# A change to a kernel

A Trainium2 kernel in raw Bass. Each change is traced through the code before it is run; then its result is given, and at the end why.

## The inputs

From the reference program:

~~~python
kernel_name = 'mk_conv_attn_hybrid_d2_conv_nchw512_r4_dbc99f'
~~~

The reference program's inputs, by name, type and shape:

~~~text
x: float32 [16, 128, 28, 28]
L0_conv_dw_w: float32 [128, 1, 3, 3]
L0_conv_dw_b: float32 [128]
L0_conv_bn1_g: float32 [128]
L0_conv_bn1_b: float32 [128]
L0_conv_bn1_m: float32 [128]
L0_conv_bn1_v: float32 [128]
L0_conv_pw_w: float32 [128, 128, 1, 1]
L0_conv_pw_b: float32 [128]
L0_conv_bn2_g: float32 [128]
L0_conv_bn2_b: float32 [128]
L0_conv_bn2_m: float32 [128]
L0_conv_bn2_v: float32 [128]
L1_attn_Wq: float32 [128, 128]
L1_attn_Wk: float32 [128, 128]
L1_attn_Wv: float32 [128, 128]
L1_ffn_Wr: float32 [128, 8]
L1_ffn_W1: float32 [8, 128, 512]
L1_ffn_b1: float32 [8, 512]
L1_ffn_W2: float32 [8, 512, 128]
L1_ffn_b2: float32 [8, 128]
~~~

## The kernel

This version passes the check below. Parts that the changes do not touch are left out, as marked.

~~~python
from contextlib import ExitStack
import concourse.bass as bass
from concourse import mybir
F32 = mybir.dt.float32
F16 = mybir.dt.float16
BF16 = mybir.dt.bfloat16
I32 = mybir.dt.int32
U32 = mybir.dt.uint32
ALU = mybir.AluOpType
ACT = mybir.ActivationFunctionType
AX = mybir.AxisListType
P = 128
IMAGES, SIDE = 16, 28
L = SIDE * SIDE
HALF = L // 2
TOKENS = IMAGES * L
TT, NT = 112, 7
PAD = SIDE + 2
TAPS = 9
PARTS, GROUP_CHANNELS = 4, 32
PLANE = PAD * PAD
EPS = 1e-5
BELOW_QK = 0.25 - 2.0 ** -26
GROUP = 4
DW_THRESH, PW_THRESH = 4.0, 0.001
V_THRESH = 0.3
E, HID = 8, 512
FC = HID // P
WSCALE = 64.0
TILE = 256
REGION = TOKENS + TILE
TILES = (2 * TOKENS + E * (TILE - 1)) // TILE
LEAST_TILES = 2 * TOKENS // TILE
XROWS = E * REGION + (TILES - LEAST_TILES + 1) * TILE
ROW = 2 * P + 6
SKIP = 1.0e6
MAXT = TOKENS // TILE + 1
BANK = 512
DEEP = 4
# ... lines 40 to 46 stand in the diff
SUM_DEEP, SUM_AHEAD = 4, 2
# ... lines 48 to 57 stand in the diff
WEIGHTS_AT = {1: (0, 1, 2, 3), 2: (4, 5), 3: (6, 7)}
FIRST_WEIGHTS = 4
HIGH_AT = {2: (0, 1, 2, 3), 3: (4, 5), 4: (6, 7)}
HIGH_OF = {n: k for k, ns in HIGH_AT.items() for n in ns}
LOADS_AT = {0: (0, 1, 2, 3), 1: (4, 5), 2: (6, 7)}
SPARE_AT = 4
CHANNEL_PARAMETERS = ("dw_b", "pw_b", "bn1_g", "bn1_b", "bn1_m", "bn1_v", "bn2_g", "bn2_b", "bn2_m", "bn2_v")
GN = 2 * NT
LOGITS = NT * P
NORMS = 2 * NT + 1
STEPS = IMAGES + 3
OVER_FIRST = (IMAGES * L - 2 * E * HID) // L
assert max(WEIGHTS_AT) < OVER_FIRST + 3 < 10
LOOP_FROM, LOOP_TO = 10, IMAGES - 2
SUM_PARTS = 7
DVE_STEPS = {"x": 4, "norm": 7, "z": 15}
def build(nc, a, out):
    xs16 = nc.dram_tensor("dispatched_rows", (XROWS, ROW), F16, kind="Internal").ap()
    xs = xs16.bitcast(U32)
    ys = nc.dram_tensor("expert_rows", (2 * TOKENS, P), F32, kind="Internal").ap()
    planes = nc.dram_tensor("conv_planes", (2, 2, P, PLANE), F16, kind="Internal").ap()
    x_img = a["x"].rearrange("b c h w -> b c (h w)")
    out_img = out.rearrange("b c h w -> b c (h w)")
    with ExitStack() as ctx:
        def sb(name, shape, dt):
            return ctx.enter_context(nc.sbuf_tensor(name, shape, dt))
        def sem(name):
            return ctx.enter_context(nc.semaphore(name))
        psum = [ctx.enter_context(nc.psum_tensor(f"pair_{n}", [P, 2 * BANK], F32)) for n in "abcd"]
        pa, pb, pc, pd = psum
        ident = sb("ident", [P, P], F32)
        ident16 = sb("ident16", [P, P], F16)
        group_avg = sb("group_avg", [P, P], F32)
        before = sb("before", [P, P], BF16)
        table_warm = sb("table_warm", [P, 1], F32)
        ones = sb("ones", [P, P], BF16)
        causal = sb("causal", [P, TT], BF16)
        w_t = sb("w_t", [P, 4, P], F32)
        chan = sb("chan", [P, 10], F32)
        dw_w = sb("dw_w", [P, PARTS, TAPS], F32)
        dw64 = sb("dw64", [P, PARTS, TAPS], F32)
        dw16 = sb("dw16", [P, PARTS, TAPS], F16)
        same = sb("same", [P, GROUP_CHANNELS], F32)
        bn = sb("bn", [P, 2, 8], F32)
        wr = sb("wr", [P, E], F32)
        wr_c = sb("wr_c", [P, E], F32)
        avg_all = sb("avg_all", [P, P], F32)
        w1 = sb("w1", [P, 2, E * HID], F16)
        w2 = sb("w2", [P, 2, E * HID], F16)
        b2 = sb("b2", [P, E * P], F16)
        b2_tmp = sb("b2_tmp", [1, 2, E * P], F16)
        two_rows = sb("two_rows", [P, P], F16)
        below_qk = sb("below_qk", [P, 1], F32)
        xb_x1 = sb("xb_x1", [P, 4 * L], F32)
        xb = xb_x1[:, 0:2 * L].rearrange("p (u l) -> p u l", u=2)
        x1 = xb_x1[:, 2 * L:4 * L].rearrange("p (u l) -> p u l", u=2)
        pad_words = PLANE + PARTS * PLANE
        conv_y = sb("conv_y", [P, pad_words + 3 * L], F32)
        plane = conv_y[:, 0:PLANE].bitcast(F16).rearrange("p (n c) -> p n c", n=2)
        padx = plane.rearrange("p n (h w) -> p n h w", h=PAD)
        stacked = conv_y[:, PLANE:pad_words].bitcast(F16).rearrange("p (u g c) -> p u g c", u=2, g=PARTS)
        stacked_rows = stacked.rearrange("p u g (h w) -> p u g h w", h=PAD)
        xn64 = conv_y[:, pad_words:pad_words + L]
        h1 = conv_y[:, pad_words + L:pad_words + 2 * L]
        h2 = conv_y[:, pad_words + 2 * L:pad_words + 3 * L]
        gs = sb("gs", [P, 32], F32)
        gst = sb("gst", [P, 12], F32)
        pw_masked = sb("pw_masked", [P, P], F32)
        st = sb("st", [TT, 2 * NT * 6], F32)
        ln = sb("ln", [TT, 5, 2 * NT], F32)
        var = sb("var", [P, NORMS], F32)
        root = sb("root", [P, NORMS], F32)
        newt = sb("newt", [P, 2, NORMS], F32)
        rstd = sb("rstd", [P, NORMS], F32)
        shift = sb("shift", [P, NORMS], F32)
        p1_area = sb("p1_area", [P, FETCHED * 2 * NT * P], F32)
        taken = [0]
        def part(words):
            taken[0] += words
            assert taken[0] <= FETCHED * 2 * NT * P, taken
# ... lines 138 to 147 left out
        t2_all = sb("t2_all", [P, IMAGES * L], F32)
        staged = t2_all[:, IMAGES * L - 2 * E * HID:IMAGES * L].rearrange("p (n e h) -> p n e h", n=2, e=E)
# ... lines 150 to 192 left out
        S = {n: sem(n) for n in (
# ... lines 194 to 201 left out
            "t2t_ready", "logit_read", "xn2_ready", "hi_ready", "lo_ready", "chosen_ready", "rank_ready", "rank_read",
# ... lines 203 to 214 left out
        PAIRS = IMAGES // 2
        def some(value):
            return not (isinstance(value, int) and value <= 0)
        class Step:
            def __init__(self, k, j, u, held=False):
                self.k, self.j, self.u, self.held = k, j, u, held
            def image(self, d):
                if isinstance(self.k, int) and not 0 <= self.k - d < IMAGES:
                    return None
                if isinstance(self.k, int) and self.held != (d == 4 and self.k - d >= HELD):
# ... lines 225 to 238 left out
        def weights_of(step):
            return WEIGHTS_AT.get(step.k, ()) if isinstance(step.k, int) else ()
        def table(engine, entries, t, count, most):
            if isinstance(t, int):
# ... lines 243 to 256 left out
        def _(sp):
# ... lines 258 to 302 left out
            def body(step):
# ... lines 304 to 306 left out
                if step.image(3):
                    i, _, u = step.image(3)
                    sp.wait_ge(S["t2_ready"], i + 1)
                    if isinstance(i, int) and i == OVER_FIRST:
                        sp.wait_ge(S["w_lo_ready"], 2 * E)
                    sp.dma_start(t2_all[:, bass.ds(i * L, L)], t2[:, u, :]).then_inc(S[f"t2_kept_{u}"], 16)
                    if not isinstance(i, int) or i + 2 < IMAGES:
# ... lines 314 to 317 left out
                if step.image(0) and (not isinstance(step.k, int) or step.k + 2 < IMAGES):
# ... lines 319 to 324 left out
                if isinstance(step.k, int):
# ... lines 326 to 351 left out
            y_img = ys.rearrange("(b p r) d -> b p (r d)", b=IMAGES, p=TT)
# ... lines 353 to 363 left out
            for t in range(AHEAD, TILES):
                if PADS_AT <= t < PADS_AT + E:
                    place_pad(t - PADS_AT)
# ... lines 367 to 382 left out
            for i in range(EARLY_IMAGES, IMAGES):
                load_y(i)
        @block.gpsimd
        def _(pool):
# ... lines 387 to 470 left out
            for t in range(TILES):
                for i in range(HELD, IMAGES):
                    at = HELD_AT[i - HELD] + 8
# ... lines 474 to 479 left out
        def _(pe):
# ... lines 481 to 513 left out
                    gate(f"stacked_{u}", 64 * j + 64)
                for tap in range(first, end):
                    ky, kx = tap // 3, tap % 3
                    for h in range(2):
                        for g in range(PARTS):
                            last = T.matmul(pa[g * GROUP_CHANNELS:(g + 1) * GROUP_CHANNELS, h * BANK:h * BANK + HALF], tap_w[:, g, tap, :],
                                            stacked_rows[:, u, g, ky + 14 * h:ky + 14 * h + 14, kx:kx + SIDE],
                                            start=(tap == 0), stop=(tap == TAPS - 1), tile_position=(0, g * GROUP_CHANNELS))
                if end == TAPS:
                    last.then_inc(S["conv_ready"], 1)
            def pointwise(step, i):
                if len(weights_of(step)) == 2:
                    pe.wait_ge(S["w_centred"], weights_of(step)[-1] + 1)
                if step.image(4):
                    pe.wait_ge(S["xn2_ready"], i - 2)
                pe.wait_ge(S["pwm_ready"], i + 1)
                pe.wait_ge(S["h1_ready"], i + 1)
                for h in range(2):
                    last = T.matmul(pd[:, h * BANK:h * BANK + HALF], pw_masked[:], h1[:, h * HALF:(h + 1) * HALF], start=True, stop=True)
                last.then_inc(S["pw_ready"], 1)
            def turn_x1(step, i, u):
                if isinstance(i, int) and i == 0:
                    pe.wait_ge(S["w_centred"], FIRST_WEIGHTS)
                if some(i):
                    pe.wait_ge(S["sq_ready"], i)
                pe.wait_ge(S["x1_ready"], i + 1)
                for t in range(NT):
                    last = T.transpose(pb[0:TT, t * P:(t + 1) * P], x1[:, u, t * TT:(t + 1) * TT], ident[:])
                last.then_inc(S["t1_ready"], 1)
            def turn_xn(i):
                pe.wait_ge(S["xn1_ready"], i + 1)
                for t in range(NT):
                    last = T.transpose(pb[:, t * P:t * P + TT], xn[:, t, :], ident[0:TT, 0:TT])
                last.then_inc(S["xnt_ready"], 1)
            def project(pair, w, ready):
                for c0, c1 in ((0, BANK), (BANK, L)):
                    last = T.matmul(pair[:, c0:c1], w_t[:, w, :], xt[:, c0:c1], start=True, stop=True)
                last.then_inc(S[ready], 1)
            def queries(step, i):
                if step.image(4):
                    pe.wait_ge(S["rank_read"], i - 1)
                pe.wait_ge(S["xt_ready"], i + 1)
                project(pb, 0, "q_ready")
            def keys(step, i):
                if step.image(1):
                    pe.wait_ge(S["h1_ready"], i + 2)
                project(pa, 1, "k_ready")
            def values(i):
                if some(i):
                    pe.wait_ge(S["t2_ready"], i)
                pe.wait_ge(S["xt_ready"], i + 1)
                for t in range(NT):
                    last = T.matmul(pc[0:TT, t * P:(t + 1) * P], xt[:, t * TT:(t + 1) * TT], w_t[:, 2, :], start=True, stop=True)
                last.then_inc(S["v_ready"], 1)
            def scores(step, i, ts):
                for t in ts:
                    width = L - t * TT
                    if t == 0:
                        pe.wait_ge(S["sk_ready"], i + 1)
                        pe.wait_ge(S["sq_ready"], i + 1)
                    if t == 1:
                        pe.wait_ge(S["sv_ready"], i + 1)
                        if step.image(0):
                            pe.wait_ge(S["gvar_ready"], i + 4)
                    if 2 <= t < 6:
                        pe.wait_ge(S["seen_ready"], i * NT + t - 1)
                    if t == 6:
                        pe.wait_ge(S["seen_ready"], i * NT + t)
                    for c0 in range(0, width, BANK):
                        c1 = min(c0 + BANK, width)
                        last = T.matmul(score_pair(t)[0:TT, c0:c1], sk[:, t * TT:(t + 1) * TT], sq[:, t * TT + c0:t * TT + c1], start=True, stop=True)
                    last.then_inc(S["score_ready"], 1)
            def attend(i):
                pe.wait_ge(S["tri_ready"], i + 1)
                pe.wait_ge(S["sv_ready"], i + 1)
                for h in range(2):
                    tiles = [t for t in range(NT) if t * TT < (h + 1) * HALF]
                    for t in tiles:
                        l0 = max(t * TT, h * HALF)
                        last = T.matmul(pc[:, h * BANK + l0 - h * HALF:h * BANK + HALF], sv[:, t * P:(t + 1) * P],
                                        seen[:, t * L + l0:t * L + (h + 1) * HALF], start=(t == 0), stop=(t == tiles[-1]))
                last.then_inc(S["att_ready"], 1)
            def turn_t2(i, u):
                pe.wait_ge(S["h2_ready"], min(i + 3, IMAGES) if isinstance(i, int) else i + 3)
                pe.wait_ge(S["t2_ready"], i + 1)
                for t in range(NT):
                    T.transpose(pd[0:TT, t * P:(t + 1) * P], t2[:, u, t * TT:(t + 1) * TT], ident[:])
            def logits(u):
                for t in range(NT):
                    last = T.matmul(pd[0:TT, LOGITS + t * E:LOGITS + (t + 1) * E], t2[:, u, t * TT:(t + 1) * TT], wr_c[:], start=True, stop=True)
                last.then_inc(S["t2t_ready"], 1)
            def rank(i, pair):
                pe.wait_ge(S["chosen_ready"], i + 1)
                T.matmul(pair[:, 0:(NT + 1) * E], before[0:TT, :], chosen[:, :], start=True, stop=False)
                for t in range(NT):
                    n_after = NT - t
                    last = T.matmul(pair[:, (t + 1) * E:(NT + 1) * E].rearrange("p (t e) -> p t e", e=E), ones[0:TT, :],
                                    chosen[:, t * E:(t + 1) * E].rearrange("p (k e) -> p k e", k=1).broadcast_to([TT, n_after, E]),
                                    start=False, stop=(t == NT - 1))
                last.then_inc(S["rank_ready"], 1)
            def body(step):
                norm, cnv, add, att, moe = (step.image(d) for d in range(5))
                if norm:
                    if isinstance(step.k, int) and step.k == 2:
                        pe.wait_ge(S["w_centred"], FIRST_WEIGHTS)
                    group_mean(norm[0])
                if isinstance(step.k, int) and step.k == 0:
                    turn_weights()
                if moe:
                    turn_t2(moe[0], moe[2])
                    logits(moe[2])
                if att:
                    scores(step, att[0], (0, 1))
                if add:
                    turn_x1(step, add[0], add[2])
                if att:
                    scores(step, att[0], (2, 3, 4, 5))
                if cnv:
                    conv(step, *cnv, 0, 2)
                if att:
                    scores(step, att[0], (6,))
                if cnv:
                    conv(step, *cnv, 2, 7)
                if att:
                    attend(att[0])
                if len(weights_of(step)) == 2:
                    weight_means(weights_of(step), step.k)
                if add:
                    turn_xn(add[0])
                if cnv:
                    conv(step, *cnv, 7, 9)
                if len(weights_of(step)) == 4:
                    weight_means(weights_of(step)[:2], step.k)
                if add:
                    values(add[0])
                if moe:
                    rank(moe[0], pb)
                if add:
                    keys(step, add[0])
                if cnv:
                    pointwise(step, cnv[0])
                if len(weights_of(step)) == 4:
                    weight_means(weights_of(step)[2:], step.k)
                if add:
                    queries(step, add[0])
            steps(pe, body)
            def held_t2(i):
                pe.wait_ge(S["h2_ready"], IMAGES)
                pe.wait_ge(S["rank_read"], i)
                pe.wait_ge(S["xn2_ready"], i)
                pe.wait_ge(S["t2_ready"], i + 1)
                for t in range(NT):
                    T.transpose(pa[0:TT, t * P:(t + 1) * P], t2[:, i % 2, t * TT:(t + 1) * TT], ident[:])
                for t in range(NT):
                    last = T.matmul(pa[0:TT, LOGITS + t * E:LOGITS + (t + 1) * E], t2[:, i % 2, t * TT:(t + 1) * TT], wr_c[:], start=True, stop=True)
                last.then_inc(S["t2t_ready"], 1)
            pe.wait_ge(S["tables_early"], 1)
            pe.wait_ge(S["b2_moved"], 32)
            pe.wait_ge(S["w_lo_ready"], 2 * E)
            pe.wait_ge(S["rank_read"], HELD)
            pe.wait_ge(S["xn2_ready"], HELD)
            def hidden(t):
                w0 = experts[t] * HID
                hp, slot = (pb, pc)[t % 2], t % DEEP
                if some(2 * (t - 1)):
                    pe.wait_ge(S["g_ready"], 2 * (t - 1))
# ... lines 680 to 707 left out
            pe.wait_ge(S["t2_ready"], IMAGES)
            hidden(1)
            for t in range(TILES):
                for i in range(HELD, IMAGES):
                    if t == HELD_AT[i - HELD]:
                        held_t2(i)
                    if t == HELD_AT[i - HELD] + 8:
                        pe.wait_ge(S["xn2_ready"], i + 1)
# ... lines 716 to 728 left out
            for i in range(IMAGES):
                turn_sum(i)
        @block.scalar
        def _(act):
# ... lines 733 to 747 left out
            def high_plane(i):
                if some(16 * i):
                    act.wait_ge(S["plane_out"], 16 * i)
                elif isinstance(i, int):
# ... lines 752 to 755 left out
            def first_relu(i):
                if isinstance(i, int) and i == 0:
# ... lines 758 to 791 left out
            def high_rows(i, j, u):
                if some(16 * 2 * NT * j):
                    act.wait_ge(S[f"sent_{u}"], 16 * 2 * NT * j)
                act.wait_ge(S["xn2_ready"], i + 1)
# ... lines 796 to 804 left out
            def body(step):
# ... lines 806 to 821 left out
                if isinstance(step.k, int) and step.k == 0:
# ... lines 823 to 827 left out
                if moe:
                    if some(moe[0]):
                        act.wait_ge(S["lo_ready"], moe[0])
                    norm_rows(xf, pd, NT, range(NT), "xn2_ready", P - 1)
                    high_rows(*moe)
                for n in HIGH_AT.get(step.k, ()) if isinstance(step.k, int) else ():
# ... lines 834 to 864 left out
            for t in range(TILES):
                for i in range(HELD, IMAGES):
                    at = HELD_AT[i - HELD]
# ... lines 868 to 872 left out
                    if at + 4 <= t < at + 8:
                        norm_rows(xf, pa, NT, range(2 * (t - at - 4), min(2 * (t - at - 3), NT)), "xn2_ready", P - 1)
# ... lines 875 to 882 left out
            for i in range(IMAGES):
                act.wait_ge(S["o_ready"], i + 1)
                act.dma_start(out_img[i], o[:, i % SUM_DEEP, :]).then_inc(S[f"out_{i % SUM_DEEP}"], 16)
            for u in range(SUM_DEEP):
                act.wait_ge(S[f"out_{u}"], 16 * IMAGES // SUM_DEEP)
        @block.vector
        def _(dve):
# ... lines 890 to 1081 left out
            def body(step):
                norm, cnv, add, att, moe = (step.image(d) for d in range(5))
                following = step.image(-1) if not isinstance(step.k, int) or step.k + 1 < IMAGES else None
# ... lines 1085 to 1099 left out
                if isinstance(step.k, int) and step.k == 0:
# ... lines 1101 to 1115 left out
                if isinstance(step.k, int) and step.k == 1:
# ... lines 1117 to 1122 left out
                for n in HIGH_AT.get(step.k, ()) if isinstance(step.k, int) else ():
# ... lines 1124 to 1134 left out
                if isinstance(step.k, int) and step.k == EARLY_IMAGES + 3:
                    keep_early()
                if isinstance(step.k, int) and step.k == EARLY_IMAGES + 4:
# ... lines 1138 to 1246 left out
            for t in range(TILES):
                for i in range(HELD, IMAGES):
                    at, step = HELD_AT[i - HELD], held_step(i)
# ... lines 1250 to 1263 left out
                if LATE_TABLES_AT <= t < LATE_TABLES_AT + LATE_PARTS:
                    late_tables(t - LATE_TABLES_AT)
# ... lines 1266 to 1289 left out
            for i in range(IMAGES):
                if i + SUM_AHEAD < IMAGES:
# ... lines 1292 to 1311 left out
~~~

## The check

Each version is built for the chip and then run in the instruction-level simulator with its race detector on. The run must end, and the outputs must be finite and agree with the reference within bounds. A version can fail by a data race, a semaphore race, a deadlock, NaN or inf, wrong values, a read of memory that it has not written, or a refusal by the build. The simulator fills memory that was never written with NaN and refuses most reads of bytes that still belong to an earlier tile.

## Change 1, to the kernel above

~~~diff
--- before.py
+++ after.py
@@ -40,7 +40,7 @@
 EARLY_IMAGES = 13
 EARLY = -(-(2 * EARLY_IMAGES * L - E * (TILE - 1)) // TILE)
 LATE = TILES - EARLY
-HELD = IMAGES - 2
+HELD = IMAGES - 1
 AHEAD = 4
 KNOWN = -(-((2 * EARLY_IMAGES * L + E * (TILE - 1)) // TILE + 1) // DEEP) * DEEP
 FETCHED, ROW_BUFFERS = 6, 8
@@ -48,10 +48,10 @@
 STORE_BATCHES = 4
 TAKE = 16
 STORE_DEEP = STORE_BATCHES * DEEP
-HELD_AT = (0, 12)
-LATE_TABLES_AT = 26
+HELD_AT = (0,)
+LATE_TABLES_AT = 14
 LATE_PARTS = 6
-PADS_AT = 44
+PADS_AT = 30
 POOL_CONSTS, FIRST_CONSTS = 31, 5
 W_LOADS = 16
 GELU_HALF = FC // 2
~~~

### Trace

1. The diff, in order.
   - Hunk 1: `HELD` goes 14 → 15. This moves image 14 from the held path (`held_t2`, pa) into `body` (`turn_t2`, pd; `rank(..., pb)`). It touches `xn2_ready`, `rank_read`, `h2_ready` and `t2_ready`.
   - Hunk 2: `HELD_AT` (0, 12) → (0,), `LATE_TABLES_AT` 26 → 14, `PADS_AT` 44 → 30. These are tile indices only.

2. Do the lists fit? `range(HELD, IMAGES)` is now {15}, so `HELD_AT[i - HELD]` uses index 0 only. Image 14 must run somewhere: `STEPS = IMAGES + 3` = 19, so k ends at 18, where `image(4)` is 14. Since 14 < HELD, it is returned for the non-held step. No image is lost or repeated.

3. Do the late moves keep their spacing? The last held image began at 12 and tables at 26, a distance of 14. Now they are at 0 and 14, again 14. Tables end at 14 + 6 = 20 and pads occupy 30..37. TILES = (25088 + 2040)//256 = 105 and EARLY = ceil(18344/256) = 72, so both ranges fall inside the loop and before the late tiles. SP runs tile 30 with AHEAD = 4, near compute tile 26, after 20. The pad waits are omitted; the printed distances show no cycle.

4. Which stages run at the last steps?
   - k=16: moe 12, att 13, add 14, cnv 15.
   - k=17: moe 13, att 14, add 15, no cnv.
   - k=18: moe 14 (new), att 15, no add, no cnv.

   Before the change k=18 had no moe, so this is the first pair of successive moe steps with no pointwise between them.

5. pb at k=18: does `rank(14, pb)` overwrite live data? `queries` at k=17 wrote pb for image 15. At k=18 `scores` at t=0 waits for `sq_ready` 16 before `rank`, so that q read is over. `rank(13)` was read before `queries`, by `rank_read` i-1 = 14. The wait on `xt_ready` goes with the missing add, but k=17 `queries` already waited for `xt_ready` 16. pb closes.

6. pd at k=18: `turn_t2` writes seven transposes and `logits` the columns from 896. Who still reads image 13's rows there? ScalarE does: `norm_rows(xf, pd, NT, range(NT), "xn2_ready", P - 1)`, whose completion for image 13 is `xn2_ready` = 14.

7. How is that read ordered in an ordinary step? `pointwise` has `if step.image(4): pe.wait_ge(S["xn2_ready"], i - 2)`. At k=16, i=15 and the value is 13, covering images 0..12. `turn_t2(13)` at k=17 then rests safely on it. At k=17 cnv is None, so no wait for 14 follows.

8. Does `turn_t2(14)` wait for it itself? Its waits are `h2_ready` min(17, 16) = 16 and `t2_ready` 15. The h2 count of 16 is reached from image 15's pointwise at k=16, before the image-13 transposes. It says nothing of the later ScalarE read.

9. Can another k=17 wait carry the order?
   - `t2_ready` 15 is already waited for by `values(15)` at k=17, before `rank(13)`. It marks attention of image 14.
   - `chosen_ready` 14 means the logits were used, not the normalised rows.
   - `rank_read` 14 means the rank in pb was read.
   - `xn1_ready` 16 and `xt_ready` 16 concern image 15.

   None names the second-norm read. The producers on VectorE and part of the ScalarE body are omitted, so an indirect link through their program order cannot be excluded. The printed code treats the conditions as separate, though: `held_t2` waits for both `rank_read` i and `xn2_ready` i, and PE waits for both at HELD after the steps.

10. Consequence: PE can reach k=18 while ScalarE normalises image 13 out of pd, and writes the same banks. The Trainium skill's PSUM page says a TensorE write with a ScalarE read in the same bank and quadrant collides unless it is semaphore-guarded. The TensorE queue order does not hold back ScalarE. The old code sent image 14 through pa with the explicit `xn2_ready` wait, which is now gone.

11. The held image 15: `held_t2(15)` waits for `h2_ready` 16, `rank_read` 15, `xn2_ready` 15 and `t2_ready` 16. Image 15 uses t2 slot 1, image 14 slot 0. Hidden work in pb follows `rank_read` 15. This path closes.

12. Weighing: counts, indices and late schedule hold together, so no hang is indicated. The missing `xn2_ready` 14 between k=17 and k=18 in pd is the first fault met. An unseen indirect order is the only escape. The forecast is a data race in pd.

Verdict before the run: it fails with a data race (chance of passing: 35 in 100).

### Result

The version failed with a data race.

~~~text
PsumBankConflict: PSUM bank conflict (core 0): PE WRITE(pair_d) and the earlier Activation READ(pair_d) both use PSUM bank 6, partitions 0-31, and nothing orders them: the earlier instruction is Activation instruction #481 and engine PE is only synchronized with Activation instructions through #477.
Prior Instruction I-18480 : ACT Activation out=[dt.float32@p1_area_set+2064:[[10752, 112], [1, 127]]] in=[dt.float32@pair_d_set+384:[[1024, 112], [1, 127]], dt.float32@shift_set+10:[[15, 112], [1, 1]], dt.float32@rstd_set+10:[[15, 112], [1, 1]], 0] func=ActivationFunctionType.Identity 
Current Instruction I-5449 :  PE Matmult wait:S[t2_ready]>=15 out=[dt.float32@pair_d_set:[[1024, 112], [1, 128]]] in=[dt.float32@ident_set:[[128, 128], [1, 128]], dt.float32@p1_area_set+3808:[[10752, 128], [1, 112]]] start_tensor_calc=True stop_tensor_calc=True is_transpose=True tile_size=(128, 128) tile_position=(0, 0) 
~~~

## Trying a fix

Steps 7 to 10 found this: at k=18 `turn_t2` for image 14 (`t2_ready>=15`) writes pair_d bank 6 while Activation #481 still reads pair_d+384, tile 3, for image 13. PE is ordered only through #477. The cure tried: `turn_t2` itself waits for `xn2_ready` i, with or without a preceding `pointwise`.

~~~diff
--- before.py
+++ after.py
@@ -596,4 +596,6 @@
             def turn_t2(i, u):
                 pe.wait_ge(S["h2_ready"], min(i + 3, IMAGES) if isinstance(i, int) else i + 3)
+                if some(i):
+                    pe.wait_ge(S["xn2_ready"], i)
                 pe.wait_ge(S["t2_ready"], i + 1)
                 for t in range(NT):
~~~

For image 14 the wait asks for `xn2_ready` 14, the end of image 13's normalisation. Earlier steps already get the same count from the preceding `pointwise`, so no cycle arises there. The logits of image 13 are covered by `chosen_ready` 14, waited for in `rank` at k=17. The remaining risk is a left-out VectorE or ScalarE line that assumed image 14 was held, or a second race in the shifted late schedule. Chance of passing: 77 in 100.

The patched version passed the check.

The run confirms the added wait; the patched version was not run on a chip. It cures the fault: the count binds at k=18 only, since earlier steps already get it from `pointwise`. The change stays whole, and only the overlap of image 14's first transposes with image 13's normalisation is given up. That `chosen_ready` 14 covers image 13's logits rests on left-out VectorE lines, so it is likely.

## Why change 1 failed

Two engines on one PSUM bank and quadrant must be ordered. The rule comes from the message and the Trainium skill's PSUM page. Before the change the last `turn_t2` in the steps was image 13's, and image 14 went to `pa` through `held_t2`, which waits for `xn2_ready` itself. By that page an overlap on a chip raises `PSUM_COLLISION` and corrupts reads, so the harm is real where timing lets them meet.

The trace in hindsight. Steps 7 and 8 decided it, and they hold. The result settles step 9's doubt: no indirect order through the omitted producers reaches the read. Step 3's closing of the tile-loop moves rested on left-out lines, and step 5's closing of pb did not see `score_pair`. The patched version keeps both and passed, which supports them in the simulator.

To carry over. When a change moves one more iteration into a pipeline's drain, list the waits held by stages that no longer run there, and check that each reused PSUM pair still waits for its previous reader.
